# A change to a kernel

A Trainium2 kernel in raw Bass. Each change is traced through the code before it is run; then its result is given, and at the end why.

## The inputs

The reference program's inputs, by name, type and shape:

~~~text
x: float32 [4, 512, 256]
cond_2048: float32 [4, 512]
mask_BxSx1_fk1: float32 [4, 512, 1]
mask_BxS_ff1: float32 [4, 512]
L0_cond_ln_w: float32 [256]
L0_cond_ln_b: float32 [256]
L0_cond_Wq: float32 [256, 256]
L0_cond_bq: float32 [256]
L0_cond_Wk: float32 [256, 256]
L0_cond_bk: float32 [256]
L0_cond_Wv: float32 [256, 256]
L0_cond_bv: float32 [256]
L0_cond_W_emb: float32 [512, 512]
L0_cond_b_emb: float32 [512]
L0_cond_ln2_w: float32 [256]
L0_cond_ln2_b: float32 [256]
L0_cond_W_out: float32 [256, 256]
L0_cond_b_out: float32 [256]
L1_cond_norm_w: float32 [256]
L1_cond_norm_b: float32 [256]
L1_cond_q_w: float32 [256, 256]
L1_cond_q_b: float32 [256]
L1_cond_k_w: float32 [256, 256]
L1_cond_k_b: float32 [256]
L1_cond_v_w: float32 [256, 256]
L1_cond_v_b: float32 [256]
L1_cond_emb_w: float32 [512, 512]
L1_cond_emb_b: float32 [512]
L1_cond_sb_norm_w: float32 [256]
L1_cond_sb_norm_b: float32 [256]
L1_cond_out_w: float32 [256, 256]
L1_cond_out_b: float32 [256]
~~~

## The kernel

This version passes the check below. Parts that the changes do not touch are left out, as marked.

~~~python
from contextlib import ExitStack
import numpy as np
import concourse.bass as bass
from concourse import mybir
P = 128
B, T, D, TE = 4, 512, 256, 512
NT = T // P
KT = D // P
H0, DH0 = 8, 32
H1, DH1 = 16, 16
G, HG = 4, 4
EPS = 1e-5
MASKED = 1.0e6
N_COLS = 46
SPLIT = 6 * DH1
# ... lines 16 to 20 left out
PLACES_Q = (slice(0, 3), slice(3, 5), slice(5, 6))
PLACES_K = (slice(1, 6, 2), slice(2, 5, 2), slice(0, 1))
# ... lines 23 to 26 left out
AX = mybir.AxisListType
class Signal:
    def __init__(self, sem, per_batch):
        self.sem, self.per_batch = sem, per_batch
    def at(self, b, k):
        return b * self.per_batch + k
class Chain:
    def __init__(self, engine, steps, b):
        self.engine, self.steps, self.b, self.k = engine, steps, b, 0
    def __call__(self, instruction):
        self.k += 1
        instruction.then_inc(self.steps.sem, 1)
        self.engine.wait_ge(self.steps.sem, self.steps.at(self.b, self.k))
def build(nc, a, out):
    with ExitStack() as ctx:
        def sb(name, shape, dt=F32):
            return ctx.enter_context(nc.sbuf_tensor(name, shape, dt))
        def sem(name):
            return ctx.enter_context(nc.semaphore(name))
        def counted(name, per_batch):
            return Signal(sem(name), per_batch)
        consts = sb("consts", [P, 2 * P + B + 2])
        ident = consts[:, 0:P]
# ... lines 50 to 80 left out
        film = by_batch[:, 0:8, :].rearrange("p (i c f) b -> p i c f b", i=2, c=2)
        minus_half = sb("minus_half", [P, NT])
        eps_col = sb("eps_col", [P, NT])
        x = sb("x", [P, B, NT, D])
        xn = [sb("xn_in", [P, NT, D]), sb("xn_mid", [P, NT, D])]
        xn_t = sb("xn_t", [P, KT, T])
        stats = [sb(f"stats{i}", [P, NT, 6]) for i in range(2)]
# ... lines 88 to 93 stand in the diff
        half_h = sb("half_h", [P, KT, T])
        tanh_h = sb("tanh_h", [P, KT, T])
        y = sb("y", [P, NT, D])
        mask1_part = sb("mask1_part", [B, 3, T], BF16)
        qk = sb("qk", [P, KT, 2, T])
        qk_rest = sb("qk_rest", [P, KT, 2, T])
        qk_part = sb("qk_part", [P, 3, KT, 2, T], BF16)
# ... lines 101 to 109 left out
        v1 = sb("v1", [P, NT, H1, 32])
# ... lines 111 to 118 left out
        qv = in_probs(0, 4).rearrange("p (n d) -> p n d", d=2 * D)
        k_exp = in_probs(4, KT).rearrange("p (f t) -> p f t", t=T)
        q_exp = in_probs(6, 2).rearrange("p (n d) -> p n d", d=D)
        q_t = sb("q_t", [P, KT, T])
        k_tok = sb("k_tok", [P, NT, D])
        mask0_wide = sb("mask0_wide", [P, T])
        att = sb("att", [P, KT, P])
# ... lines 126 to 128 left out
        q_max = sb("q_max", [P, NT, H0])
        q_sum = sb("q_sum", [P, NT * H0])
        q_rec = sb("q_rec", [P, NT * H0])
        ps = ctx.enter_context(nc.psum_tensor("ps", [P, 8, 512], F32))
        scratch = nc.dram_tensor("scratch", (KT, 2, SPLIT, P // DH1, T), BF16, kind="Internal").ap()
# ... lines 134 to 136 left out
        OUTPUT = 5
        TURNED = 6
        SIDE = 7
        loads = ("cols", "ident", "x_first", "w_k0_qv0", "vectors", "masks", "w_qkv1", "w_emb", "w_out", "x_rest")
# ... lines 141 to 144 left out
        s_v1_clear, s_bias1_read = sem("s_v1_clear"), sem("s_bias1_read")
# ... lines 146 to 148 left out
        rstd_ready = [counted(f"rstd_ready{i}", 1) for i in range(4)]
        xn_ready = [counted(f"xn_ready{i}", NT) for i in range(4)]
# ... lines 151 to 154 left out
        silu_ready = [counted(f"silu_ready{i}", KT) for i in range(2)]
        out_ps = [counted(f"out_ps{i}", 2) for i in range(2)]
        plus_ready = [counted(f"plus_ready{i}", 1) for i in range(2)]
        x_ready = [counted(f"x_ready{i}", 2) for i in range(2)]
        mask0_loaded = counted("mask0_loaded", 16)
        k0_ps = counted("k0_ps", KT)
        qv_ps = counted("qv_ps", NT)
# ... lines 162 to 170 stand in the diff
        q_t_ready = counted("q_t_ready", 1)
        att_ps = counted("att_ps", 1)
        att_ready = counted("att_ready", 1)
        y_ps = counted("y_ps", 1)
        y0_ready = counted("y0_ready", 1)
        qk_ps = counted("qk_ps", 2 * KT)
        qk_ready = counted("qk_ready", 2 * KT)
# ... lines 178 to 189 left out
        max_row_ps = counted("max_row_ps", G)
        max_row_ready = counted("max_row_ready", G)
        max_loaded = [counted(f"max_loaded{g}", 2 * 16) for g in range(G)]
        s_ps = counted("s_ps", G * NT * HG)
        probs_ready = counted("probs_ready", G * NT * HG)
        probs_used = counted("probs_used", G * NT)
        o_copied = counted("o_copied", G)
# ... lines 197 to 212 stand in the diff
        block = ctx.enter_context(nc.Block())
        rows = lambda v: v.rearrange("(c p) n -> p c n", p=P)
# ... lines 215 to 221 stand in the diff
                both(b)
        def maxima_at(pre, att_b, s):
            g, m = divmod(s + 2 + NT, HG)
            if g < G:
                return (att_b, g, m)
            return (pre, g - G, m)
        def rows_turned_at(pre, att_b, s):
# ... lines 229 to 239 left out
        def _(sp):
            def load(name, dst, src):
                sp.dma_start(dst, src).then_inc(loaded[name], 16)
            def load_mask(b):
                sp.dma_start(mask0_wide[:, :], a["mask_BxSx1_fk1"][b].rearrange("t a -> a t").to_broadcast([P, T])
# ... lines 245 to 250 left out
            load("ident", consts[:, :], a["consts"])
            load("vectors", vec[:, :], a["vectors"].rearrange("(a n) -> a n", a=1).to_broadcast([P, 5 * D]))
# ... lines 253 to 269 left out
            def keep(b, f, part):
                ready = (part0_ready, part1_ready, part2_ready)[part]
                for side, places in enumerate((PLACES_Q[part], PLACES_K[part])):
# ... lines 273 to 276 left out
                    sp.dma_start(to, qk_part[:, part, f, side, :].unsqueeze(1).to_broadcast([P, n, T])
                                 ).then_inc(part_kept[f].sem, 16)
            def load_stack(b, g):
                f, h = divmod(g * HG, P // DH1)
# ... lines 281 to 284 left out
                sp.dma_start(k_stack[R_MASK:R_MASK + 3, g * HG:(g + 1) * HG, :],
                             mask1_scratch[bass.ds(b, 1)].rearrange("a r t -> r a t").to_broadcast([3, HG, T])
# ... lines 287 to 293 left out
            def turn(pre, att_b, post, beside=lambda s: None):
# ... lines 295 to 303 left out
                if pre is not None:
                    keep(pre, 0, 1)
                    keep(pre, 0, 2)
                    if att_b is None:
                        sp.wait_ge(s_mask_kept, 16)
                        sp.wait_ge(s_setup_pool, SETUP_POOL)
# ... lines 310 to 321 left out
                if post is not None:
                    sp.wait_ge(x_ready[1].sem, x_ready[1].at(post, 2))
                    sp.dma_start(out[post].rearrange("(n p) d -> p n d", p=P), tokens_of(post)).then_inc(stored.sem, 16)
# ... lines 325 to 330 left out
            sp.wait_ge(stored.sem, stored.at(B - 1, 16))
        @block.gpsimd
        def _(pool):
            k0 = [0]
            def link(instruction):
                k0[0] += 1
                instruction.then_inc(s_setup_pool, 1)
# ... lines 338 to 343 stand in the diff
                assert k0[0] == SETUP_POOL
                pool.wait_ge(loaded["masks"], 2 * 16)
                link(nc.gpsimd.tensor_scalar(mask1_rest[:, 0, :], mask1_rows, 1.0, MASKED, ALU.subtract, ALU.mult))
                link(nc.gpsimd.tensor_copy(mask1_part[:, 0, :], mask1_rest[:, 0, :]))
                link(nc.gpsimd.tensor_tensor(mask1_rest[:, 1, :], mask1_rest[:, 0, :], mask1_part[:, 0, :], ALU.subtract))
                link(nc.gpsimd.tensor_copy(mask1_part[:, 1, :], mask1_rest[:, 1, :]))
                link(nc.gpsimd.tensor_tensor(mask1_rest[:, 2, :], mask1_rest[:, 1, :], mask1_part[:, 1, :], ALU.subtract))
                nc.gpsimd.tensor_copy(mask1_part[:, 2, :], mask1_rest[:, 2, :]).then_inc(s_mask_parts, 1)
            def norm(i, b):
                m = i % 2
# ... lines 354 to 360 stand in the diff
                nc.gpsimd.tensor_tensor(tokens_of(b), tokens_of(b), bias_out[:, layer:layer + 1, :].to_broadcast([P, NT, D]),
                                        ALU.add).then_inc(plus_ready[layer].sem, 1)
            def stage_a(b):
                norm(0, b)
                pool.wait_ge(loaded["vectors"], 16)
                plus_bias(0, b)
                pool.wait_ge(plus_ready[0].sem, plus_ready[0].at(b, 1))
                clear()
                pool.wait_ge(loaded["x_rest"], 16)
            def both(b):
                norm(0, b + 1)
                plus_bias(0, b + 1)
                norm(1, b)
            layer0(pool, stage_a, both)
            def split(b, f):
                pool.wait_ge(part0_ready.sem, part0_ready.at(b, f + 1))
                nc.gpsimd.tensor_tensor(qk_rest[:, f, :, :], qk[:, f, :, :], qk_part[:, 0, f, :, :], ALU.subtract
                                        ).then_inc(rest_ready.sem, 1)
                pool.wait_ge(part1_ready.sem, part1_ready.at(b, f + 1))
                nc.gpsimd.tensor_tensor(qk_part[:, 2, f, :, :], qk_rest[:, f, :, :], qk_part[:, 1, f, :, :], ALU.subtract
                                        ).then_inc(part2_ready.sem, 1)
            def last_b(s):
                if s == Y_AT:
                    norm(1, B - 1)
            def turn(pre, att_b, post, beside=lambda s: None):
                if pre is not None:
# ... lines 387 to 398 stand in the diff
        def _(act):
            act.wait_ge(loaded["cols"], 16)
            nc.scalar.activation(cond_tanh[:, :, :], cond, ACT.Tanh, scale=0.5).then_inc(s_tanh_c, 1)
# ... lines 402 to 407 stand in the diff
                                     scale=film_now[:, f:f + 1]).then_inc(half_ready[layer].sem, 1)
            def tanh(layer, b):
                act.wait_ge(half_ready[layer].sem, half_ready[layer].at(b, KT))
                nc.scalar.activation(tanh_h[:, :, :], half_h[:, :, :], ACT.Tanh).then_inc(tanh_ready[layer].sem, 1)
            def a_exp_k(b):
                for f in range(KT):
# ... lines 414 to 427 stand in the diff
            def modulated(b, bank):
                for f in range(KT):
# ... lines 430 to 435 stand in the diff
                    act.wait_ge(s_part_ps, i + 1)
# ... lines 437 to 453 stand in the diff
                act.wait_ge(qk_ps.sem, qk_ps.at(b, 2 * f + side + 1))
                nc.scalar.activation(qk[:, f, side, :], ps[:, SIDE, :], ACT.Identity, bias=bias_col[:, 1 + side, f:f + 1]
                                     ).then_inc(qk_ready.sem, 1)
            def first_part(b, f):
                if not first(b):
                    act.wait_ge(part_kept[f].sem, part_kept[f].at(b - 1, 3 * 16))
                act.wait_ge(qk_ready.sem, qk_ready.at(b, 2 * f + 2))
                nc.scalar.copy(qk_part[:, 0, f, :, :], qk[:, f, :, :]).then_inc(part0_ready.sem, 1)
            def second_part(b, f):
                act.wait_ge(rest_ready.sem, rest_ready.at(b, f + 1))
                nc.scalar.copy(qk_part[:, 1, f, :, :], qk_rest[:, f, :, :]).then_inc(part1_ready.sem, 1)
            def exponential(b, s, hh):
# ... lines 466 to 471 left out
                nc.scalar.activation(probs[:, s % PROBS, hh, :], ps[:, SCORES + u % 3, :], ACT.Exp
                                     ).then_inc(probs_ready.sem, 1)
            def take_o(b, g):
# ... lines 475 to 479 left out
                nc.scalar.copy(o_sb[:, g % 2, :], ps[:, OUTPUT, :]).then_inc(o_copied.sem, 1)
# ... lines 481 to 509 left out
        def _(dve):
            k0 = [0]
            def link(instruction):
                k0[0] += 1
                instruction.then_inc(s_setup_dve, 1)
                dve.wait_ge(s_setup_dve, k0[0])
            def weights0():
                dve.wait_ge(loaded["cols"], 16)
                nc.vector.tensor_copy(ln_b_wide[:, :, :, :], ln_b[:, :, :].unsqueeze(3).to_broadcast([P, 2, KT, P])
                                      ).then_inc(s_wide, 1)
                dve.wait_ge(s_tanh_c, 1)
                link(nc.vector.memset(cond_t[:, :, :], 0.0))
                now = cond_t[:, :, 0:B]
                link(nc.vector.scalar_tensor_tensor(now, cond_tanh[:, :, :], 1.0, cond, ALU.add, ALU.mult))
                nc.vector.tensor_scalar(now, now, 0.5, None, ALU.mult).then_inc(s_cond_t, 1)
            def gains(layer, weights):
                for f in range(KT):
                    for wt in weights:
                        last = nc.vector.tensor_scalar(wt[:, f, :], wt[:, f, :], ln_w[:, layer, f:f + 1], None, ALU.mult)
                return last
            def biases0():
                dve.wait_ge(s_bias0_ps, 1)
                gains(0, (w_k0, w_qv0)).then_inc(s_weights0, 1)
                nc.vector.tensor_tensor(bias_col[:, 0, :], ps[:, 4, 0:KT], bias_col_in[:, 0, :], ALU.add)
                dve.wait_ge(loaded["vectors"], 16)
                link(nc.vector.tensor_tensor(bias_qv0[:, :], ps[:, 5, :], bias_qv0_in, ALU.add))
            def rest_of_setup():
                dve.wait_ge(loaded["ident"], 16)
                nc.vector.tensor_copy(ident_bf[:, :], ident).then_inc(s_ident_bf, 1)
                dve.wait_ge(s_bias1_ps, 1)
                nc.vector.tensor_tensor(bias_col[:, 1:3, :], ps[:, 4, 32:32 + 2 * KT].rearrange("p (i f) -> p i f", f=KT),
                                        bias_col_in[:, 1:3, :], ALU.add)
                nc.vector.tensor_tensor(bias_v1[:, :], ps[:, 5, D:2 * D], bias_v1_in, ALU.add)
                nc.vector.tensor_tensor(emb[:, :, :, :], ps[:, 4, 0:2 * 4 * B].rearrange("p (i o b) -> p i o b", i=2, o=4),
                                             b_emb[:, :, :].unsqueeze(3).to_broadcast([P, 2, 4, B]), ALU.add
                                        ).then_inc(s_bias1_read, 1)
                link(gains(1, (w_q1, w_k1, w_v1)))
                dve.wait_ge(s_bias1_read, 1)
                link(nc.vector.tensor_scalar(emb_s1[:, :, :, :], emb[:, :, 0:KT, :], 1.0, 0.5, ALU.add, ALU.mult))
                nc.vector.tensor_tensor(film[:, :, 0, :, :], emb_s1[:, :, :, :],
                                        ln2_w[:, :, :].unsqueeze(3).to_broadcast([P, 2, KT, B]), ALU.mult)
                link(nc.vector.tensor_tensor(emb_t[:, :, :, :], emb_s1[:, :, :, :],
                                             ln2_b[:, :, :].unsqueeze(3).to_broadcast([P, 2, KT, B]), ALU.mult))
                for i in range(2):
                    last = nc.vector.scalar_tensor_tensor(film[:, i, 1, :, :], emb[:, i, KT:2 * KT, :], 0.5,
                                                          emb_t[:, i, :, :], ALU.mult, ALU.add)
                last.then_inc(s_setup, 1)
                dve.wait_ge(s_setup, 1)
            def token_stats(i, src, n):
                return nc.vector.bn_stats(stats[i % 2][:, n, :], src[:, n, :])
            def mean_and_variance(i, b):
                m = i % 2
                nc.vector.tensor_copy(spare[:, i:i + 1], stats[m][:, 0, 0:1])
                for n in range(NT):
                    last = nc.vector.bn_aggr(mean_var[m][:, n, :], stats[m][:, n, :])
                last.then_inc(stats_ready[i].sem, 1)
            def norm_stats(i, b, src, step):
                for n in range(NT):
                    last = token_stats(i, src, n)
                step(last)
                mean_and_variance(i, b)
            def norm_tile(i, b, src, n):
                m = i % 2
                if n == 0:
                    dve.wait_ge(stats_ready[i].sem, stats_ready[i].at(b, 1))
                    dve.wait_ge(rstd_ready[i].sem, rstd_ready[i].at(b, 1))
                nc.vector.tensor_scalar(xn[m][:, n, :], src[:, n, :], mean_var[m][:, n, 0:1], rstd[m][:, n:n + 1],
                                        ALU.subtract, ALU.mult).then_inc(xn_ready[i].sem, 1)
            def norm_apply(i, b, src):
                for n in range(NT):
                    norm_tile(i, b, src, n)
            def silu(layer, b, f):
                if f == 0:
                    dve.wait_ge(tanh_ready[layer].sem, tanh_ready[layer].at(b, 1))
                nc.vector.scalar_tensor_tensor(tanh_h[:, f, :], tanh_h[:, f, :], 1.0, half_h[:, f, :],
                                               ALU.add, ALU.mult).then_inc(silu_ready[layer].sem, 1)
            def residual(layer, b, j, bank):
                if j == 0:
                    dve.wait_ge(plus_ready[layer].sem, plus_ready[layer].at(b, 1))
                dve.wait_ge(out_ps[layer].sem, out_ps[layer].at(b, j + 1))
                tiles = x[:, bass.ds(b, 1), 2 * j:2 * j + 2, :].rearrange("p a n d -> p (a n) d")
                nc.vector.tensor_tensor(tiles, ps[:, bank, :].rearrange("p (n d) -> p n d", d=D), tiles,
                                        ALU.add).then_inc(x_ready[layer].sem, 1)
            def this_batch(dst, first, count, b):
                return nc.vector.tensor_copy(dst, by_batch[:, first:first + count, bass.ds(b, 1)].rearrange("p a b -> p (a b)"))
            class A:
                def __init__(self, b):
# ... lines 597 to 604 stand in the diff
                def keys(self, f):
                    dve.wait_ge(k0_ps.sem, k0_ps.at(self.b, f + 1))
                    self.step(nc.vector.scalar_tensor_tensor(k_exp[:, f, :], ps[:, 2 + f, :], bias_col[:, 0, f:f + 1],
                                                             mask0_wide[:, :], ALU.add, ALU.add))
                    nc.vector.tensor_reduce(k_negmax[:, f:f + 1], k_exp[:, f, :], AX.X, ALU.max, negate=True
                                            ).then_inc(k_max_ready.sem, 1)
                    if f == KT - 1:
                        self.step(this_batch(mask_now[:, :], 8, NT, self.b))
# ... lines 613 to 707 stand in the diff
                    last_stage.residual()
            def maximum(b, g, m, n):
                i = (g * HG + m) * NT + n
                dve.wait_ge(a_ps.sem, a_ps.at(b, i + 1))
                nc.vector.tensor_reduce(row_max[:, g, n, m:m + 1], ps[:, MAXIMA + i % 2, :], AX.X, ALU.max
                                        ).then_inc(a_read.sem, 1)
            def split_max(b, g):
                step = Chain(dve, dve_att, b)
                step.k = 2 * g
                dve.wait_ge(a_read.sem, a_read.at(b, (g + 1) * HG * NT))
                step(nc.vector.tensor_scalar(max_part[:, g, :, 0, :], row_max[:, g, :, :], -1.0, None, ALU.mult))
                step(nc.vector.tensor_tensor(max_rest[:, g, :, :], row_max[:, g, :, :], max_part[:, g, :, 0, :], ALU.add))
                nc.vector.tensor_scalar(max_part[:, g, :, 1, :], max_rest[:, g, :, :], -1.0, None, ALU.mult
# ... lines 721 to 727 left out
            def normalise(b, g):
                step = Chain(dve, norm_y, b)
                step.k = g
                dve.wait_ge(o_tp_ps.sem, o_tp_ps.at(b, g + 1))
                o = ps[:, TURNED, :].rearrange("p (n h c) -> p n h c", n=NT, h=HG)
                step(nc.vector.reciprocal(o_rec[:, g, :, :], o[:, :, :, DH1]))
                nc.vector.tensor_tensor(
                    y[:, :, g * HG * DH1:(g + 1) * HG * DH1].rearrange("p n (h l) -> p n h l", l=DH1),
                    o[:, :, :, 0:DH1], o_rec[:, g, :, :].unsqueeze(3).to_broadcast([P, NT, HG, DH1]), ALU.mult
                ).then_inc(y1_done.sem, 1)
            def take_v(b, j):
                dve.wait_ge(v_ps.sem, v_ps.at(b, j + 1))
                nc.vector.tensor_tensor(v_sum[:, 2 * j:2 * j + 2, :], ps[:, SIDE, :].rearrange("p (n d) -> p n d", d=D),
                                        bias_v1[:, :].unsqueeze(1).to_broadcast([P, 2, D]), ALU.add
                                        ).then_inc(v_sum_ready.sem, 1)
                if j == 1:
                    this_batch(mask_now[:, :], 12, NT, b).then_inc(mask_now_ready.sem, 1)
            def mask_v(b, n):
# ... lines 746 to 750 left out
                nc.vector.tensor_scalar(v1[:, n, :, 0:DH1], v_sum[:, n, :].rearrange("p (h l) -> p h l", l=DH1),
                                        mask_now[:, n:n + 1], None, ALU.mult).then_inc(v1_ready.sem, 1)
            def read_side(pre, post, s):
                if post is not None and s in OUT_AT:
                    residual(1, post, OUT_AT.index(s), SIDE)
                if pre is not None and s in V_AT:
                    take_v(pre, V_AT.index(s))
            def between(pre, att_b, post, s, n):
                if n == 0:
                    read_side(pre, post, s - 1)
                if pre is not None:
                    src = tokens_of(pre)
                    if s == 0:
                        last = token_stats(2, src, n)
                        if n == NT - 1:
                            Chain(dve, dve_pre, pre)(last)
                            mean_and_variance(2, pre)
                    if s == 1:
                        norm_tile(2, pre, src, n)
                    if n == 2 and s >= STEPS - 2:
                        mask_v(pre, s - (STEPS - 2))
                if post is not None:
                    if s == 1 and n == 1:
                        normalise(post, G - 1)
                    if s == 3:
# ... lines 776 to 778 left out
                        if n == NT - 1:
                            step = Chain(dve, dve_post, post)
                            step(last)
                            mean_and_variance(3, post)
                            step(this_batch(film_now[:, :], 2 * KT, 2 * KT, post))
# ... lines 784 to 807 left out
        def _(pe):
            mm = nc.tensor.matmul
            def bias_column(to, wt, layer):
                for o in range(KT):
                    for f in range(KT):
                        last = mm(to[:, o:o + 1], wt[:, f, o * P:(o + 1) * P], ln_b[:, layer, f:f + 1],
                                  start=(f == 0), stop=(f == KT - 1))
                return last
            def bias_row(to, wt, layer):
                for f in range(KT):
                    last = mm(to, ln_b_wide[:, layer, f, :], wt[:, f, :], start=(f == 0), stop=(f == KT - 1))
                return last
            def rest_of_setup():
                pe.wait_ge(qv_read.sem, 1)
                pe.wait_ge(loaded["w_emb"], 2 * 16)
                pe.wait_ge(s_cond_t, 1)
                for i in range(2):
                    for c in range(TE // P):
                        last = mm(ps[32 * c:32 * c + 32, 6 + i, :], cond_t[:, c, :], w_emb[i][:, c, :], start=True, stop=True)
# ... lines 827 to 829 left out
                for side, wt in enumerate((w_q1, w_k1)):
                    for f in range(KT):
                        c = KT * side + f
                        last = mm(ps[32 * c:32 * c + 32, 5, 0:D], ln_b_wide[:, 1, f, 0:32], wt[:, f, :], start=True, stop=True)
                last.then_inc(s_part_ps, 1)
                for i in range(2):
                    pe.wait_ge(s_part, i + 1)
                    for o in range(4):
                        q = (i * 4 + o) * B
                        mm(ps[:, 4, q:q + B], cond_part[:, i, o * P:(o + 1) * P], sum_batches, start=True, stop=True)
                pe.wait_ge(s_part, 3)
                for o in range(KT):
                    last = mm(ps[:, 4, 32 + o:32 + 2 * KT:KT], bias_part[:, o * P:(o + 1) * P], sum_sides, start=True, stop=True)
# ... lines 843 to 850 left out
            pe.wait_ge(loaded["ident"], 16)
            def turn_xn(i, b, f, bank):
                for n in range(NT):
                    if f == 0:
                        pe.wait_ge(xn_ready[i].sem, xn_ready[i].at(b, n + 1))
                    last = nc.tensor.transpose(ps[:, bank, n * P:(n + 1) * P], xn[i % 2][:, n, f * P:(f + 1) * P], ident)
                last.then_inc(tp_ready[i].sem, 1)
            def turn_half(i, b, f, bank, half):
                for n in (2 * half, 2 * half + 1):
                    if f == 0:
                        pe.wait_ge(xn_ready[i].sem, xn_ready[i].at(b, n + 1))
                    last = nc.tensor.transpose(ps[:, bank, n * P:(n + 1) * P], xn[i % 2][:, n, f * P:(f + 1) * P], ident)
                if half == 1:
                    last.then_inc(tp_ready[i].sem, 1)
            def features(bank, wt, o):
                for f in range(KT):
                    last = mm(ps[:, bank, :], wt[:, f, o * P:(o + 1) * P], xn_t[:, f, :], start=(f == 0), stop=(f == KT - 1))
                return last
            def tokens(out_cols, left, wt, n, width):
                for f in range(KT):
                    last = mm(out_cols, left[:, f, n * P:(n + 1) * P], wt[:, f, 0:width], start=(f == 0), stop=(f == KT - 1))
                return last
            def project_out(layer, b, j, bank):
                pe.wait_ge(silu_ready[layer].sem, silu_ready[layer].at(b, KT))
                for n in (2 * j, 2 * j + 1):
                    last = tokens(ps[:, bank, (n % 2) * D:(n % 2 + 1) * D], tanh_h, w_out[layer], n, D)
                last.then_inc(out_ps[layer].sem, 1)
            def a_turn(b):
                for f in range(KT):
                    turn_xn(0, b, f, f)
            def a_keys(b):
                pe.wait_ge(xnt_ready[0].sem, xnt_ready[0].at(b, KT))
                for o in range(KT):
                    features(2 + o, w_k0, o).then_inc(k0_ps.sem, 1)
            def a_qv(b, tiles):
                for n in tiles:
# ... lines 887 to 893 stand in the diff
                    for f in range(KT):
# ... lines 895 to 927 stand in the diff
                a_keys(b)
# ... lines 929 to 960 stand in the diff
                    pe.wait_ge(stack_loaded[g].sem, stack_loaded[g].at(b, 3 * 16))
                i = h * NT + n
                if i >= 2:
                    pe.wait_ge(a_read.sem, a_read.at(b, i - 1))
                elif not first(b):
                    pe.wait_ge(a_read.sem, a_read.at(b - 1, STEPS * HG + i - 1))
                mm(ps[:, MAXIMA + i % 2, :], q_stack[0:K_MAX, h, n * P:(n + 1) * P], k_stack[0:K_MAX, h, :],
# ... lines 968 to 980 left out
            def scores(b, s, hh):
# ... lines 982 to 990 left out
                mm(ps[:, SCORES + u % 3, :], k_stack[0:K_EXP, g * HG + hh, m * P:(m + 1) * P], q_stack[0:K_EXP, g * HG + hh, :],
                   start=True, stop=True).then_inc(s_ps.sem, 1)
            def weigh(b, s):
# ... lines 994 to 1001 left out
                for hh in range(HG):
                    pe.wait_ge(probs_ready.sem, probs_ready.at(b, HG * s + hh + 1))
                    last = mm(ps[32 * hh:32 * hh + 32, OUTPUT, :], v1[:, m, g * HG + hh, :], probs[:, s % PROBS, hh, :],
                              start=(m == 0), stop=(m == NT - 1))
                last.then_inc(probs_used.sem, 1)
            def turn_o(b, g):
# ... lines 1008 to 1014 left out
                for n in range(NT):
                    last = nc.tensor.transpose(ps[:, TURNED, n * P:(n + 1) * P], o_sb[:, g % 2, n * P:(n + 1) * P], ident)
                last.then_inc(o_tp_ps.sem, 1)
            def side(pre, post, s, half):
                if pre is not None:
# ... lines 1020 to 1026 left out
                    if s in QK_AT[0] + QK_AT[1]:
# ... lines 1028 to 1036 left out
                        last = mm(ps[:, SIDE, :], wt[:, half, o * P:(o + 1) * P], xn_t[:, half, :],
# ... lines 1038 to 1040 left out
                    if s in V_AT:
                        j = V_AT.index(s)
                        if half == 0 and j == 0:
                            pe.wait_ge(qk_ready.sem, qk_ready.at(pre, 4))
                            if post is not None:
                                pe.wait_ge(x_ready[1].sem, x_ready[1].at(post, 2))
# ... lines 1047 to 1051 left out
                if post is not None:
# ... lines 1053 to 1059 left out
                    if s in OUT_AT:
# ... lines 1061 to 1065 left out
                        if half == 0 and j == 1:
                            pe.wait_ge(x_ready[1].sem, x_ready[1].at(post, 1))
# ... lines 1068 to 1099 left out
def kernel(**inputs):
# ... lines 1101 to 1105 left out
    by_feature = lambda v: v.reshape(*v.shape[:-1], KT, P // DH1, DH1).swapaxes(-1, -2).reshape(v.shape)
# ... lines 1107 to 1119 left out
    arrays["consts"] = np.concatenate([
        row[:, None] == row, row[:, None] // DH0 == row // DH0, row[:, None] % 32 == np.arange(B),
# ... lines 1122 to 1128 left out
~~~

## The check

Each version is built for the chip and then run in the instruction-level simulator with its race detector on. The run must end, and the outputs must be finite and agree with the reference within bounds. A version can fail by a data race, a semaphore race, a deadlock, NaN or inf, wrong values, a read of memory that it has not written, or a refusal by the build. The simulator fills memory that was never written with NaN and refuses most reads of bytes that still belong to an earlier tile. The race detector takes semaphore waits and drains, with what follows from them, as order. Queue order serves between TensorE's matmuls and transposes, except in the row-tile case below; on another engine it does not order a compute instruction's write after an earlier compute instruction's read, whatever the distance. It also counts as data races, when nothing orders them, two engines on one PSUM bank and 32-partition quadrant, reads included; two matmuls from different row tiles of one tiling mode into one bank and quadrant; and two Pool instructions in which different Q7 cores both read or both write the same 16 partitions, the cores being counted from each operand's start partition. A wait on an engine's compute instruction covers its earlier compute instructions. Most reads of SBUF or PSUM bytes last written under another tensor's name are refused, padding included.

## Change 1, to the kernel above

~~~diff
--- before.py
+++ after.py
@@ -88,6 +88,9 @@
         mean_var = [sb(f"mean_var{i}", [P, NT, 2]) for i in range(2)]
         var_eps = [sb(f"var_eps{i}", [P, NT]) for i in range(2)]
         rstd = [sb(f"rstd{i}", [P, NT]) for i in range(2)]
+        mean_rstd = [sb(f"mean_rstd{i}", [P, NT]) for i in range(2)]
+        shift = [sb(f"shift{i}", [P, NT]) for i in range(2)]
+        minus_one = sb("minus_one", [P, NT])
         spare = sb("spare", [P, 8])
         film_now = sb("film_now", [P, 2 * KT])
         mask_now = sb("mask_now", [P, NT])
@@ -162,9 +165,9 @@
         qv_read = counted("qv_read", NT)
         k_max_ready = counted("k_max_ready", KT)
         k_exp_ready = counted("k_exp_ready", KT)
-        q_cent_ready = counted("q_cent_ready", 1)
-        q_exp_ready = counted("q_exp_ready", 1)
-        v0_ready = counted("v0_ready", 1)
+        q_cent_ready = counted("q_cent_ready", 2)
+        q_exp_ready = counted("q_exp_ready", 2)
+        v0_ready = counted("v0_ready", NT)
         k_tok_ps = counted("k_tok_ps", 1)
         k_tok_ready = counted("k_tok_ready", 1)
         q_t_ps = counted("q_t_ps", 1)
@@ -197,16 +200,15 @@
         o_tp_ps = counted("o_tp_ps", G)
         y1_done = counted("y1_done", G)
         stored = counted("stored", 16)
-        a_done = counted("a_done", 1)
-        dve_a = counted("dve_a", 9)
-        dve_b = counted("dve_b", 2)
+        dve_a = counted("dve_a", 7)
+        dve_b = counted("dve_b", 5)
         dve_pre = counted("dve_pre", 1)
         dve_att = counted("dve_att", 2 * G)
         norm_y = counted("norm_y", G)
         dve_post = counted("dve_post", 2)
         mask_now_ready = counted("mask_now_ready", 1)
-        pool_norm = [counted(f"pool_norm{i}", 1) for i in range(4)]
-        SETUP_POOL = 4
+        pool_norm = [counted(f"pool_norm{i}", 3 if i < 2 else 1) for i in range(4)]
+        SETUP_POOL = 5
         STEPS = G * NT
         XN_PRE, QK_AT, XN_POST, OUT_AT, V_AT = (1, 2), ((3, 4), (7, 8)), (5, 6), (9, 10), (11, 12)
         SECOND_PART = (6, 10)
@@ -215,7 +217,7 @@
         tokens_of = lambda b: x[:, bass.ds(b, 1), :, :].rearrange("p a n d -> p (a n) d")
         def first(b):
             return isinstance(b, int) and b == 0
-        TURN_AT, ATT_AT, Y_AT, APPLY_AT, XN_AT, SILU_AT, LAST_AT = 0, 2, 4, 4, 6, 7, 9
+        TURN_AT, ATT_AT, Y_AT, NORM_AT, XN_AT, SILU_AT, LAST_AT = 0, 1, 2, 3, 6, 7, 8
         def layer0(engine, stage_a, both):
             stage_a(0)
             with engine.Fori(0, B - 1) as b:
@@ -338,6 +340,7 @@
                 pool.wait_ge(s_setup_pool, k0[0])
             link(nc.gpsimd.memset(minus_half[:, :], -0.5))
             link(nc.gpsimd.memset(eps_col[:, :], EPS))
+            link(nc.gpsimd.memset(minus_one[:, :], -1.0))
             def clear():
                 link(nc.gpsimd.memset(q_stack[SPLIT:P, :, :], 1.0))
                 link(nc.gpsimd.memset(k_stack[SPLIT:P, :, :], 1.0))
@@ -354,7 +357,15 @@
                 pool.wait_ge(stats_ready[i].sem, stats_ready[i].at(b, 1))
                 nc.gpsimd.tensor_tensor(var_eps[m][:, :], mean_var[m][:, :, 1], eps_col[:, :], ALU.add).then_inc(pool_norm[i].sem, 1)
                 pool.wait_ge(pool_norm[i].sem, pool_norm[i].at(b, 1))
-                nc.gpsimd.tensor_tensor(rstd[m][:, :], var_eps[m][:, :], minus_half[:, :], ALU.pow).then_inc(rstd_ready[i].sem, 1)
+                root = nc.gpsimd.tensor_tensor(rstd[m][:, :], var_eps[m][:, :], minus_half[:, :], ALU.pow)
+                if i >= 2:
+                    root.then_inc(rstd_ready[i].sem, 1)
+                    return
+                root.then_inc(pool_norm[i].sem, 1)
+                pool.wait_ge(pool_norm[i].sem, pool_norm[i].at(b, 2))
+                nc.gpsimd.tensor_tensor(mean_rstd[m][:, :], mean_var[m][:, :, 0], rstd[m][:, :], ALU.mult).then_inc(pool_norm[i].sem, 1)
+                pool.wait_ge(pool_norm[i].sem, pool_norm[i].at(b, 3))
+                nc.gpsimd.tensor_tensor(shift[m][:, :], mean_rstd[m][:, :], minus_one[:, :], ALU.mult).then_inc(rstd_ready[i].sem, 1)
             def plus_bias(layer, b):
                 pool.wait_ge(xn_ready[2 * layer].sem, xn_ready[2 * layer].at(b, NT))
                 nc.gpsimd.tensor_tensor(spare[:, 4:5], eps_col[:, 0:1], eps_col[:, 0:1], ALU.add)
@@ -387,12 +398,11 @@
                     norm(2, pre)
                 for s in range(STEPS):
                     beside(s)
-                if pre is not None:
-                    plus_bias(1, pre)
                 if post is not None:
                     norm(3, post)
                 if pre is not None:
                     split(pre, 0)
+                    plus_bias(1, pre)
                     split(pre, 1)
             layer1(pool, turn, last_b)
         @block.scalar
@@ -402,6 +412,11 @@
             def take_xn_t(layer, b, f, bank):
                 act.wait_ge(tp_ready[2 * layer].sem, tp_ready[2 * layer].at(b, f + 1))
                 nc.scalar.copy(xn_t[:, f, :], ps[:, bank, :]).then_inc(xnt_ready[layer].sem, 1)
+            def norm_apply(i, b, src):
+                act.wait_ge(rstd_ready[i].sem, rstd_ready[i].at(b, 1))
+                for n in range(NT):
+                    nc.scalar.activation(xn[i % 2][:, n, :], src[:, n, :], ACT.Identity, bias=shift[i % 2][:, n:n + 1],
+                                         scale=rstd[i % 2][:, n:n + 1]).then_inc(xn_ready[i].sem, 1)
             def modulate(layer, b, f, bank):
                 act.wait_ge(tp_ready[2 * layer + 1].sem, tp_ready[2 * layer + 1].at(b, f + 1))
                 nc.scalar.activation(half_h[:, f, :], ps[:, bank, :], ACT.Identity, bias=film_now[:, KT + f:KT + f + 1],
@@ -414,14 +429,19 @@
                     act.wait_ge(k_max_ready.sem, k_max_ready.at(b, f + 1))
                     nc.scalar.activation(k_exp[:, f, :], k_exp[:, f, :], ACT.Exp, bias=k_negmax[:, f:f + 1],
                                          accum_out=k_sum[:, f:f + 1]).then_inc(k_exp_ready.sem, 1)
-            def a_exp_q(b):
-                act.wait_ge(q_cent_ready.sem, q_cent_ready.at(b, 1))
-                nc.scalar.activation(q_exp, qv[:, :, 0:D], ACT.Exp).then_inc(q_exp_ready.sem, 1)
-            def b_take(b, bank):
+            def a_half(b, j):
+                for n in (2 * j, 2 * j + 1):
+                    act.wait_ge(qv_read.sem, qv_read.at(b, n + 1))
+                    nc.scalar.activation(qv[:, n, D:2 * D], qv[:, n, D:2 * D], ACT.Copy, scale=mask_now[:, n:n + 1]
+                                         ).then_inc(v0_ready.sem, 1)
+                act.wait_ge(q_cent_ready.sem, q_cent_ready.at(b, j + 1))
+                nc.scalar.activation(q_exp[:, 2 * j:2 * j + 2, :], qv[:, 2 * j:2 * j + 2, 0:D], ACT.Exp
+                                     ).then_inc(q_exp_ready.sem, 1)
+            def b_take(b, bank, q_bank):
                 act.wait_ge(k_tok_ps.sem, k_tok_ps.at(b, 1))
                 nc.scalar.copy(k_tok[:, :, :], ps[:, bank:bank + 2, :]).then_inc(k_tok_ready.sem, 1)
                 act.wait_ge(q_t_ps.sem, q_t_ps.at(b, 1))
-                nc.scalar.copy(q_t[:, :, :], ps[:, bank + 2:bank + 4, :]).then_inc(q_t_ready.sem, 1)
+                nc.scalar.copy(q_t[:, :, :], ps[:, q_bank:q_bank + 2, :]).then_inc(q_t_ready.sem, 1)
             def take_xn(b):
                 for f in range(KT):
                     take_xn_t(0, b, f, f)
@@ -430,6 +450,7 @@
                     modulate(0, b, f, bank + f)
                 tanh(0, b)
             def stage_a(b):
+                norm_apply(0, b, tokens_of(b))
                 take_xn(b)
                 a_exp_k(b)
                 for i in range(2):
@@ -437,17 +458,23 @@
                     nc.scalar.copy(cond_part[:, i, :], ps[:, 6 + i, :]).then_inc(s_part, 1)
                 act.wait_ge(s_part_ps, 3)
                 nc.scalar.copy(bias_part, ps[:, 5, 0:D]).then_inc(s_part, 1)
-                a_exp_q(b)
+                for j in range(2):
+                    a_half(b, j)
             def both(b):
-                b_take(b, 4)
+                b_take(b, 4, 2)
+                norm_apply(0, b + 1, tokens_of(b + 1))
                 take_xn(b + 1)
+                norm_apply(1, b, y)
                 a_exp_k(b + 1)
                 modulated(b, 4)
-                a_exp_q(b + 1)
+                for j in range(2):
+                    a_half(b + 1, j)
             layer0(act, stage_a, both)
             def last_b(s):
                 if s == TURN_AT:
-                    b_take(B - 1, 0)
+                    b_take(B - 1, 0, OUTPUT)
+                if s == NORM_AT:
+                    norm_apply(1, B - 1, y)
                 if s == XN_AT:
                     modulated(B - 1, 0)
             def take_qk(b, f, side):
@@ -597,8 +624,6 @@
                     self.b, self.step = b, Chain(dve, dve_a, b)
                 def stats(self):
                     norm_stats(0, self.b, tokens_of(self.b), self.step)
-                def apply(self):
-                    norm_apply(0, self.b, tokens_of(self.b))
                 def mask(self):
                     dve.wait_ge(mask0_loaded.sem, mask0_loaded.at(self.b, 16))
                     self.step(nc.vector.tensor_scalar(mask0_wide[:, :], mask0_wide[:, :], 1.0, MASKED, ALU.subtract, ALU.mult))
@@ -613,95 +638,90 @@
                 def take_qv(self, n):
                     dve.wait_ge(qv_ps.sem, qv_ps.at(self.b, n + 1))
                     nc.vector.tensor_tensor(qv[:, n, :], ps[:, n, :], bias_qv0[:, :], ALU.add).then_inc(qv_read.sem, 1)
-                def centre(self):
-                    dve.wait_ge(qv_read.sem, qv_read.at(self.b, NT))
-                    q_in = qv[:, :, 0:D].rearrange("p n (h l) -> p n h l", l=DH0)
-                    self.step(nc.vector.tensor_reduce(q_max[:, :, :], q_in, AX.X, ALU.max))
-                    for n in range(NT):
+                def centre(self, j):
+                    dve.wait_ge(qv_read.sem, qv_read.at(self.b, 2 * j + 2))
+                    two = slice(2 * j, 2 * j + 2)
+                    q_in = qv[:, two, 0:D].rearrange("p n (h l) -> p n h l", l=DH0)
+                    self.step(nc.vector.tensor_reduce(q_max[:, two, :], q_in, AX.X, ALU.max))
+                    for n in range(2):
                         last = nc.vector.tensor_tensor(q_in[:, n], q_in[:, n],
-                                                       q_max[:, n, :].unsqueeze(2).to_broadcast([P, H0, DH0]), ALU.subtract)
+                                                       q_max[:, 2 * j + n, :].unsqueeze(2).to_broadcast([P, H0, DH0]), ALU.subtract)
                     last.then_inc(q_cent_ready.sem, 1)
-                    for n in range(NT):
-                        last = nc.vector.tensor_scalar(qv[:, n, D:2 * D], qv[:, n, D:2 * D], mask_now[:, n:n + 1], None, ALU.mult)
-                    last.then_inc(v0_ready.sem, 1)
-                def sums(self):
-                    dve.wait_ge(q_exp_ready.sem, q_exp_ready.at(self.b, 1))
-                    self.step(nc.vector.tensor_reduce(q_sum[:, :], q_exp.rearrange("p n (h l) -> p (n h) l", l=DH0), AX.X, ALU.add))
-                    self.step(nc.vector.reciprocal(q_rec[:, :], q_sum[:, :]))
+                    assert j == 0 or self.step.k == dve_a.per_batch
+            class Bst:
+                def __init__(self, b, bank, wide):
+                    self.b, self.step, self.bank, self.wide = b, Chain(dve, dve_b, b), bank, wide
+                def attention(self):
+                    this_batch(film_now[:, :], 0, 2 * KT, self.b)
                     dve.wait_ge(k_exp_ready.sem, k_exp_ready.at(self.b, KT))
                     self.step(nc.vector.reciprocal(k_rec[:, :], k_sum[:, :]))
-                    assert self.step.k == dve_a.per_batch, self.step.k
-                    this_batch(film_now[:, :], 0, 2 * KT, self.b).then_inc(a_done.sem, 1)
-            class Bst:
-                def __init__(self, b, bank):
-                    self.b, self.step, self.bank = b, Chain(dve, dve_b, b), bank
-                def attention(self):
                     dve.wait_ge(att_ps.sem, att_ps.at(self.b, 1))
                     for f in range(KT):
                         last = nc.vector.scalar_tensor_tensor(att[:, f, :], ps[:, self.bank, f * P:(f + 1) * P], k_rec[:, f:f + 1],
                                                               block_diag, ALU.mult, ALU.mult)
                     last.then_inc(att_ready.sem, 1)
+                def sums(self):
+                    dve.wait_ge(q_exp_ready.sem, q_exp_ready.at(self.b, 2))
+                    self.step(nc.vector.tensor_reduce(q_sum[:, :], q_exp.rearrange("p n (h l) -> p (n h) l", l=DH0), AX.X, ALU.add))
+                    self.step(nc.vector.reciprocal(q_rec[:, :], q_sum[:, :]))
                 def output(self):
                     dve.wait_ge(y_ps.sem, y_ps.at(self.b, 1))
                     self.step(nc.vector.tensor_tensor(y[:, :, :].rearrange("p n (h l) -> p (n h) l", l=DH0),
-                                                      ps[:, self.bank + 2:self.bank + 4, :].rearrange("p n (h l) -> p (n h) l", l=DH0),
+                                                      ps[:, self.wide:self.wide + 2, :].rearrange("p n (h l) -> p (n h) l", l=DH0),
                                                       q_rec[:, :].unsqueeze(2).to_broadcast([P, NT * H0, DH0]), ALU.mult))
                     norm_stats(1, self.b, y, self.step)
                     assert self.step.k == dve_b.per_batch
-                def apply(self):
-                    norm_apply(1, self.b, y)
                 def silu(self):
                     for f in range(KT):
                         silu(0, self.b, f)
                 def residual(self):
                     for j in range(2):
-                        residual(0, self.b, j, self.bank + 2 + j)
+                        residual(0, self.b, j, self.wide + j)
             def stage_a(b):
                 weights0()
                 st = A(b)
                 dve.wait_ge(loaded["x_first"], 16)
                 st.stats()
-                st.apply()
+                nc.vector.memset(v1[:, :, :, :], 0.0).then_inc(s_v1_clear, 1)
+                dve.wait_ge(s_v1_clear, 1)
+                nc.vector.memset(v1[:, :, :, DH1:DH1 + 1], 1.0)
                 biases0()
                 st.mask()
                 for f in range(KT):
                     if f == KT - 1:
                         dve.wait_ge(loaded["masks"], 2 * 16)
                     st.keys(f)
-                for n in range(NT):
-                    st.take_qv(n)
-                st.centre()
+                for j in range(2):
+                    st.take_qv(2 * j)
+                    st.take_qv(2 * j + 1)
+                    st.centre(j)
                 rest_of_setup()
-                st.sums()
                 dve.wait_ge(loaded["x_rest"], 16)
             def both(b):
-                new, old = A(b + 1), Bst(b, 4)
+                new, old = A(b + 1), Bst(b, 4, 6)
                 new.stats()
                 old.attention()
-                new.apply()
                 new.mask()
+                old.sums()
                 old.output()
                 new.keys(0)
                 new.keys(1)
-                old.apply()
-                for n in range(NT):
-                    new.take_qv(n)
+                new.take_qv(0)
+                new.take_qv(1)
+                new.centre(0)
                 old.silu()
-                new.centre()
+                new.take_qv(2)
+                new.take_qv(3)
+                new.centre(1)
                 old.residual()
-                new.sums()
             layer0(dve, stage_a, both)
-            nc.vector.memset(v1[:, :, :, :], 0.0).then_inc(s_v1_clear, 1)
-            dve.wait_ge(s_v1_clear, 1)
-            nc.vector.memset(v1[:, :, :, DH1:DH1 + 1], 1.0)
-            last_stage = Bst(B - 1, 0)
+            last_stage = Bst(B - 1, 0, OUTPUT)
             def last_b(s):
                 if s == ATT_AT:
                     last_stage.attention()
                 if s == Y_AT:
+                    last_stage.sums()
                     last_stage.output()
-                if s == APPLY_AT:
-                    last_stage.apply()
                 if s == SILU_AT:
                     last_stage.silu()
                 if s == LAST_AT:
@@ -887,7 +907,7 @@
                     if n >= 2:
                         pe.wait_ge(k_max_ready.sem, k_max_ready.at(b, n - 1))
                     tokens(ps[:, n, :], xn_t, w_qv0, n, 2 * D).then_inc(qv_ps.sem, 1)
-            def b_turn(b, bank):
+            def b_turn(b, bank, q_bank):
                 pe.wait_ge(k_exp_ready.sem, k_exp_ready.at(b, KT))
                 pe.wait_ge(q_exp_ready.sem, q_exp_ready.at(b, 1))
                 for n in range(NT):
@@ -895,33 +915,33 @@
                         c = (n % 2) * D + f * P
                         last = nc.tensor.transpose(ps[:, bank + n // 2, c:c + P], k_exp[:, f, n * P:(n + 1) * P], ident)
                 last.then_inc(k_tok_ps.sem, 1)
-                pe.wait_ge(a_done.sem, a_done.at(b, 1))
-                for f in range(KT):
-                    for n in range(NT):
-                        last = nc.tensor.transpose(ps[:, bank + 2 + f, n * P:(n + 1) * P], q_exp[:, n, f * P:(f + 1) * P], ident)
+                for n in range(NT):
+                    pe.wait_ge(q_exp_ready.sem, q_exp_ready.at(b, n // 2 + 1))
+                    for f in range(KT):
+                        last = nc.tensor.transpose(ps[:, q_bank + f, n * P:(n + 1) * P], q_exp[:, n, f * P:(f + 1) * P], ident)
                 last.then_inc(q_t_ps.sem, 1)
             def b_attention(b, bank):
                 pe.wait_ge(k_tok_ready.sem, k_tok_ready.at(b, 1))
-                pe.wait_ge(v0_ready.sem, v0_ready.at(b, 1))
+                pe.wait_ge(v0_ready.sem, v0_ready.at(b, NT))
                 for f in range(KT):
                     for n in range(NT):
                         last = mm(ps[:, bank, f * P:(f + 1) * P], k_tok[:, n, f * P:(f + 1) * P],
                                   qv[:, n, D + f * P:D + (f + 1) * P], start=(n == 0), stop=(n == NT - 1))
                 last.then_inc(att_ps.sem, 1)
-            def b_output(b, bank):
+            def b_output(b, wide):
                 pe.wait_ge(att_ready.sem, att_ready.at(b, 1))
                 pe.wait_ge(q_t_ready.sem, q_t_ready.at(b, 1))
                 for n in range(NT):
                     for f in range(KT):
                         c = (n % 2) * D + f * P
-                        last = mm(ps[:, bank + 2 + n // 2, c:c + P], q_t[:, f, n * P:(n + 1) * P], att[:, f, :], start=True, stop=True)
+                        last = mm(ps[:, wide + n // 2, c:c + P], q_t[:, f, n * P:(n + 1) * P], att[:, f, :], start=True, stop=True)
                 last.then_inc(y_ps.sem, 1)
             def b_turn_xn(b, bank):
                 for f in range(KT):
                     turn_xn(1, b, f, bank + f)
-            def b_project(b, bank):
+            def b_project(b, wide):
                 for j in range(2):
-                    project_out(0, b, j, bank + 2 + j)
+                    project_out(0, b, j, wide + j)
             def stage_a(b):
                 a_turn(b)
                 pe.wait_ge(s_weights0, 1)
@@ -929,32 +949,31 @@
                 a_qv(b, range(NT))
                 rest_of_setup()
             def both(b):
-                b_turn(b, 4)
+                b_turn(b, 4, 2)
+                a_turn(b + 1)
                 b_attention(b, 4)
-                a_turn(b + 1)
-                b_output(b, 4)
+                pe.wait_ge(q_t_ready.sem, q_t_ready.at(b, 1))
                 a_keys(b + 1)
+                b_output(b, 6)
                 a_qv(b + 1, (0, 1))
                 b_turn_xn(b, 4)
                 a_qv(b + 1, (2, 3))
-                b_project(b, 4)
+                b_project(b, 6)
             layer0(pe, stage_a, both)
             pe.wait_ge(s_ident_bf, 1)
             pe.wait_ge(s_setup, 1)
             pe.wait_ge(s_setup_pool, SETUP_POOL)
             def last_b(s):
                 if s == TURN_AT:
-                    b_turn(B - 1, 0)
+                    b_turn(B - 1, 0, OUTPUT)
                 if s == ATT_AT:
                     b_attention(B - 1, 0)
                 if s == Y_AT:
-                    b_output(B - 1, 0)
+                    b_output(B - 1, OUTPUT)
                 if s == XN_AT:
                     b_turn_xn(B - 1, 0)
                 if s == LAST_AT:
-                    b_project(B - 1, 0)
-                if s == LAST_AT + 1:
-                    pe.wait_ge(x_ready[0].sem, x_ready[0].at(B - 1, 2))
+                    b_project(B - 1, OUTPUT)
             def maximum(b, g, m, n):
                 h = g * HG + m
                 if m == 0 and n == 0:
~~~

### Trace

1. Hunks in order.
   - New SBUF tensors: `mean_rstd`, `shift`, `minus_one`.
   - Counts: `q_cent_ready` and `q_exp_ready` become 2, `v0_ready` NT; `a_done` goes; `dve_a` 7, `dve_b` 5, `pool_norm` 3 for i<2, `SETUP_POOL` 5; stage constants move.
   - Pool: memset of `minus_one`; `norm` computes `shift` for i<2; `plus_bias(1, pre)` moves after `split(pre, 0)`.
   - ACT: `norm_apply` writes `xn`; `a_half` masks v and exponentiates q per half; `b_take` gets `q_bank`.
   - DVE: `apply` goes; `centre(j)` per half; `sums` moves to `Bst`; the `v1` memsets move to `stage_a`; the banks become `bank` and `wide`.
   - PE: `b_turn` puts q transposes in `q_bank` (banks 2,3 in the loop, 5,6 last); `b_output` and `b_project` use `wide`; `both` is reordered.

2. Counts. `dve_a`: stats 1, mask 1, keys 2 plus `mask_now` 1, `centre` twice 1, total 7. `dve_b`: `k_rec` 1, sums 2, output 1, stats 1, total 5. Pool setup links: three memsets and two in `clear`, 5. `pool_norm`: var_eps 1, root 2, mean_rstd 3. All agree with their constants.

3. Are the new operands written first? `minus_one` is linked before any `norm`. `mean_rstd` is waited at `at(b, 2)` before the root is read and `at(b, 3)` before the final product. ACT waits `rstd_ready`, incremented by the write of `shift`. The result `x*rstd - mean*rstd` is right. The ACTIVATE takes [P,1] scale and bias pointers by the Trainium skill's ScalarE page, so `norm_apply` is legal, and so is `a_half`'s scale pointer.

4. Can Pool overwrite `shift[0]` and `rstd[0]` for b+1 while ACT still reads b? Pool waits `stats_ready[0].at(b+1, 1)`. DVE gets there after `k0_ps(b)`, which follows `xnt_ready`, `tp_ready` and the `xn_ready` of ACT's reads. Closed. The same chain orders the next bn_stats after the old bn_aggr reads.

5. Is `mask_now` ready for `a_half`? DVE writes it in `keys(1)` through the Chain, then `take_qv` increments `qv_read`, on which ACT waits. It is rewritten for b+1 after `old.sums`, which waits `q_exp_ready.at(b, 2)`, after both halves. Closed both ways.

6. `film_now` is written in `attention(b)` with no increment. ACT's `modulate` waits `tp_ready[1]`, from PE, from `xn_ready[1]`, from `rstd_ready[1]`, from `stats_ready[1]`, a later DVE instruction. A wait covers earlier ones, so this closes. The `v1` clear is waited through `s_v1_clear` before its ones column.

7. Does the loop hang? PE `b_turn(b)` needs `q_exp_ready(b)`=2 from the earlier trip; `a_turn(b+1)` needs ACT's `norm_apply(0, b+1)`, which needs `b_take` and Pool, which needs `new.stats`, DVE's first work. `attention` then gets `att_ps`; `b_output` follows `a_keys`, whose inputs ACT has copied; `old.output` precedes `keys`. ACT's `norm_apply(1, b)` follows that output, and `a_exp_k` comes after. No cycle in the printed lines.

8. PSUM banks 2 and 3 in `both`. Users in trip b: q transposes (`b_turn(b, 4, 2)`), then `a_keys(b+1)` with `2 + o`, then `a_qv(b+1, (2, 3))` into `ps[:, n, :]`. Between q transposes and keys stands `pe.wait_ge(q_t_ready.sem, q_t_ready.at(b, 1))`. Between keys and qv stands `k_max_ready.at(b, n - 1)`. The remaining pair is qv tiles 2,3 of one trip against the q transposes of the next.

9. Take the trip with b=0, which makes batch 1's tiles. PE issues `a_qv(1, (2, 3))` into banks 2 and 3, then `b_project(0, 6)`, which waits `silu_ready[0].at(0, 2)`. DVE's order is `new.take_qv(0)`, `take_qv(1)`, `centre(0)`, `old.silu()`, `take_qv(2)`, `take_qv(3)`, `centre(1)`. So the silu increment comes before DVE's reads of banks 2 and 3.

10. Next trip, b=1: `b_turn(1, 4, 2)` waits `k_exp_ready.at(1, 2)` = 4 and `q_exp_ready.at(1, 1)` = 3. The third increment is `a_half(1, 0)`: ACT waited for `qv_read.at(1, 2)` = 6 and `q_cent_ready.at(1, 1)` = 3, the work of tiles 0 and 1 alone. PE turns k into banks 4,5, then for n=0 waits `q_exp_ready.at(b, n // 2 + 1)`, again 3, and writes `ps[:, 2 + f, 0:128]`, banks 2 and 3.

11. Does anything order `take_qv(2)` and `take_qv(3)`, reading `ps[:, 2, :]` and `ps[:, 3, :]`, before those writes? They increment `qv_read` to 7 and 8. PE has no wait on 7 or 8 at that point; `q_exp_ready` = 4, which would imply both, is waited only at n=2, after n=0 and n=1 are written in both banks. The silu wait precedes the reads. `k_exp_ready` comes from `keys`, earlier still. Removed with this hunk: `a_done.at(b, 1)`, which came after `new.sums()`, and the q banks were 6 and 7 then. No edge remains.

12. The conflict is real: same bank, all four quadrants, PE write against DVE read. The Trainium skill's PSUM page says two engines on one bank and quadrant collide and must be guarded by semaphore. The transposes also overwrite columns 0:128, the q half of tiles 2 and 3, before DVE may have taken them.

13. Other banks. Banks 4,5: the last readers before `b_turn` are ACT's `modulate(b-1)`, covered by the silu wait. Banks 0,1: `take_qv(0)` and `take_qv(1)` are covered by `q_exp_ready(b, 1)`. In the last stage, `b_turn(B-1, 0, OUTPUT)` writes banks 5 and 6 after `q_exp_ready(B-1, 1)`, while DVE's `residual(0, B-2, 0)` reads bank 6 after `centre(1)`; the printed waits do not order that pair either. For b=0, part of PE's `rest_of_setup` is left out, so the finding rests on b=1 and b=2.

14. Weighing: sizes, counts and legality hold and no cycle appears. The unordered PE write against DVE's read of banks 2 and 3 exists on every schedule as a missing order, whichever access arrives first. Wrong values could follow if PE is early, but the detector meets the missing order first. The forecast is a data race on a PSUM bank.

Verdict before the run: it fails with a data race (chance of passing: 4 in 100).

### Result

The version failed with a data race.

~~~text
PsumBankConflict: PSUM bank conflict (core 0): PE WRITE(ps) and the earlier DVE READ(ps) both use PSUM bank 2, partitions 0-31, and nothing orders them: the earlier instruction is DVE instruction #91 and engine PE is only synchronized with DVE instructions through #90.
Prior Instruction I-1787 : DVE TensorTensor wait:S[qv_ps]>=R[DVE_tmp_1784] out=[dt.float32@probs_set+1024:[[4096, 128], [1, 512]]] in=[dt.float32@ps_set+1024:[[4096, 128], [1, 512]], dt.float32@bias_qv0_set:[[512, 128], [1, 512]]] op=AluOpType.add  update:S[qv_read]++1
Current Instruction I-2917 :  PE Matmult wait:S[q_exp_ready]>=R[PE_tmp_2905] out=[dt.float32@ps_set+1024:[[4096, 128], [1, 128]]] in=[dt.float32@consts_set:[[262, 128], [1, 128]], dt.float32@probs_set+3072:[[4096, 128], [1, 128]]] start_tensor_calc=True stop_tensor_calc=True is_transpose=True tile_size=(128, 128) tile_position=(0, 0) 
~~~

## Trying a fix

Steps 9 to 11 found this fault: DVE instruction #91, waiting on `qv_ps`, is a `take_qv` reading bank 2, and PE, synchronized only through #90, turns q there behind `q_exp_ready`. Step 13's last-stage pair, bank 6 against `residual(0, B-2, 0)`, lacks an edge too and is mended here.

~~~diff
--- before.py
+++ after.py
@@ -916,4 +916,5 @@
                         last = nc.tensor.transpose(ps[:, bank + n // 2, c:c + P], k_exp[:, f, n * P:(n + 1) * P], ident)
                 last.then_inc(k_tok_ps.sem, 1)
+                pe.wait_ge(qv_read.sem, qv_read.at(b, NT))
                 for n in range(NT):
                     pe.wait_ge(q_exp_ready.sem, q_exp_ready.at(b, n // 2 + 1))
@@ -966,4 +967,5 @@
             def last_b(s):
                 if s == TURN_AT:
+                    pe.wait_ge(x_ready[0].sem, x_ready[0].at(B - 2, 2))
                     b_turn(B - 1, 0, OUTPUT)
                 if s == ATT_AT:
~~~

`qv_read.at(b, NT)` counts the reads of banks 2 and 3 before the q transposes, and `x_ready[0].at(B - 2, 2)` counts both residual reads before banks 5 and 6 are reused. Each increment comes from DVE work whose PE inputs are already issued, so no cycle appears, and no count changes. The halves of q stay separate. The main risk is a second fault in the shortened last stage, whose step order rests partly on left-out lines. Chance of passing: 82 in 100.

The patched version passed the check.

The pass confirms that the two waits are enough together; no run tested either alone, and the patched version was not run on a chip. The patch cures the reported missing order and orders the bank 6 pair, whose missing edge is read from the printed waits alone, since PE's `turn` is left out. It gives up the overlap of the first q transposes with `take_qv(2)` and `take_qv(3)`, and keeps the halves. In the last stage `at(B - 2, 1)` would cover bank 6, since the second residual reads bank 7. In `b_turn`, waiting for `q_exp_ready.at(b, 2)` before the first q transpose, in place of `qv_read.at(b, NT)`, would also mend banks 2 and 3.

## Why change 1 failed

The rule is in the check and on the Trainium skill's PSUM page: two engines may not touch one bank and quadrant at once. Before the change the loop's q transposes went to banks 6 and 7, and all q transposes, those of the last stage into banks 2 and 3 included, stood behind `a_done`, which came after every `take_qv` of the batch. That page reports an error and wrong data, so a run on the chip would go wrong if the accesses overlap. No chip run was made.

The trace in hindsight. Steps 8 to 11 decided it, with the exact pair: `take_qv(2)` against the first q transpose, and 3 as the insufficient count for b=1.

Step 12 is false in "columns 0:128, the q half of tiles 2 and 3". The q half is columns 0:256; n=0 writes 0:128 and n=1 writes 128:256, both ahead of the wait for 4.

Step 13 named a second missing order, on bank 6 in the last stage. The message does not show it, and no run isolated it. The patched version orders that pair by the wait on `x_ready[0]` before the last `b_turn`.

Step 13 rightly left b=0 open because of left-out lines.

To carry over. When a PSUM result is moved to other banks and its wait is split into halves, list the last reader of each new bank and check that some wait before the first write, the first partial count or another, implies that read.
